# A change to a kernel

A Trainium2 kernel in raw Bass. Each change is traced through the code before it is run; then its result is given, and at the end why.

## The inputs

From the reference program:

~~~python
kernel_name = 'mk_cond_resid_d4_seqx_r4_e3e60c'
~~~

The reference program's inputs, by name, type and shape:

~~~text
x: float32 [8, 256, 1024]
itok_B_0_4: int32 [8]
condB_codebook: float32 [8]
itok_B_0_2: int32 [8]
itok_B_0_7: int32 [8]
L0_cond_weight: float32 [1024, 1024]
L0_cond_lora_A: float32 [5, 1024, 32]
L0_cond_lora_B_w: float32 [1024, 32]
L1_cond_weight: float32 [1024, 1024]
L1_cond_scale_log: float32 [1024, 8, 1]
L1_cond_lora_A: float32 [64, 1024]
L1_cond_lora_B: float32 [1024, 64]
L2_cond_W: float32 [1024, 1024]
L2_cond_lora_A: float32 [5, 1024, 32]
L2_cond_lora_B_w: float32 [1024, 32]
L3_cond_W: float32 [1024, 1024]
L3_cond_Wr: float32 [8, 1024]
L3_cond_A: float32 [8, 16, 1024]
L3_cond_B: float32 [8, 1024, 16]
~~~

## The kernel

This version passes the check below. Parts that the changes do not touch are left out, as marked.

~~~python
from contextlib import ExitStack
from math import factorial
import concourse.bass as bass
from concourse import mybir
ALU = mybir.AluOpType
ACT = mybir.ActivationFunctionType
AX = mybir.AxisListType
F32 = mybir.dt.float32
F32R = mybir.dt.float32r
I32 = mybir.dt.int32
U32 = mybir.dt.uint32
P = 128
LOG2E = 1.4426950408889634
LN2_HIGH = 0.693359375
LN2_LOW = -2.12194440054690583e-4
ROUND = 1.5 * (1 << 23)
EXP_TERMS = 8
EXP_LOW, EXP_HIGH = -87.0, 88.0
BANK = 512
class Chain:
    def __init__(self, eng, sem):
        self.eng, self.sem, self.n = eng, sem, 0
    def __call__(self, instruction):
        instruction.then_inc(self.sem, 1)
        self.n = self.n + 1
        self.eng.wait_ge(self.sem, self.n)
def build(nc, x, lab0, codebook, lab2, lab7, W0, A0, B0, W1, scale_log, A1, B1, W2, A2, B2, W3, Wr, A3, B3, out):
    BATCH, SEQ, D = x.shape
    LABELS, _, R = A0.shape
    R1 = A1.shape[0]
    E, RE, _ = A3.shape
    ER = E * RE
    KT = D // P
    G1 = scale_log.shape[1]
    LEVELS = codebook.shape[0]
    TILES = BATCH * SEQ // P
    PER_BATCH = SEQ // P
    C_H, C_LOGIT, C_LOW2 = D, D + ER, D + ER + E
    C_ALL = C_LOW2 + LABELS * R
    NR = ER + E
    assert (D, PER_BATCH, D // G1, ER, KT, LEVELS, R1, R) == (1024, 2, P, P, 8, 8, 64, 32)
    C_A = D + R
    PASSES = 3 * KT + 2
    B2_PASS, U_PASS = KT - 1, 3 * KT
    HALF = KT // 2
    HD = D // 2
    Q = 32
    QUARTERS = P // Q
    SEL_W, EH, EL, E_PITCH = 2 * R, 2 * R, 2 * R + NR, 2 * R + NR + LABELS * R
    E_W = EL
    STEPS = ("M1", "E1", "E2", "M2", "M4", "M6", "M5", "F11", "M7", "F21", "F22", "M3", "F12")
    LEFT = ("A12", "A11", "A21", "A22", "S3", "S2", "S1", "S4")
    SUMS = ("S1", "S3", "S2", "S4")
    COPIES = ("M1", "M6", "M5", "M7")
    OUTS = ("C11", "C21", "C22", "C12")
    def count(b, names, name, ahead=0):
        return b * len(names) + (ahead * len(names) + names.index(name) + 1)
    RIGHT = (("B11", 0), ("B21", 0), ("T4", 0), ("B11", 1), ("B21", 1), ("T4", 1), ("B11", 2), ("B21", 2), ("T4", 2),
             ("B11", 3), ("T2", 0), ("T1", 0), ("T2", 1), ("T1", 1), ("T2", 2), ("T1", 2), ("B21", 3), ("T4", 3),
             ("T2", 3), ("T1", 3), ("T3", 0), ("T3", 1), ("T3", 2), ("T3", 3), ("B22", 0), ("B22", 1), ("B22", 2),
             ("B22", 3))
    def right_count(op, k):
        return RIGHT.index((op, k)) + 1
    def sum_count(op, k):
        return k + 1 if op == "T1" else HALF + 3 * k + ("T2", "T3", "T4").index(op) + 1
    def thirds(width):
        part = -(-width // 6) * 2 if width < C_ALL else BANK
        return [(n * part, min(width, (n + 1) * part)) for n in range(3)]
    def pass_of(t):
        return t if t < B2_PASS else t + 1 if t < 3 * KT - 1 else t + 2
    def splits(t):
        return t + 1 if t <= 2 * KT else t + 2
    with ExitStack() as ctx:
        def sb(name, shape, dt=F32):
            return ctx.enter_context(nc.sbuf_tensor(name, shape, dt))
        def sem(name):
            return ctx.enter_context(nc.semaphore(name))
# ... lines 78 to 90 left out
        def place(name, at, shape, dt=F32):
            with ExitStack() as spot:
                if at:
                    spot.enter_context(nc.sbuf_tensor(f"{name}_at", [P, at // 4], F32))
                return spot.enter_context(nc.sbuf_tensor(name, shape, dt))
        T_LO = 42240
# ... lines 97 to 121 left out
        def second(w, k):
            return w[:, HALF + k, 0:HD]
        def operand(op, k):
            return {"B11": cm[:, k, 0:HD], "B21": cm[:, HALF + k, 0:HD], "B22": cm[:, HALF + k, HD:D],
                    "T1": t1[:, k], "T2": t2[:, k], "T3": cm[:, k, HD:D], "T4": t4[:, k]}[op]
        def right_lo(op, k):
            return {"B11": cm_lo[:, k, 0:HD], "B21": cm_lo[:, HALF + k, 0:HD], "B22": cm_lo[:, HALF + k, HD:D],
                    "T1": t1_lo[:, k], "T2": t2_lo[:, k], "T3": cm_lo[:, k, HD:D], "T4": t4_lo[:, k]}[op]
        RH_A, RH_B = ("T2", "T1", "T3", "B22"), ("B11", "B21", "T4")
        def right_hi(op, k):
            return rh_b[:, k, RH_B.index(op)] if op in RH_B else rh_a[:, k, RH_A.index(op)]
        xr = [place("xr0", 137984, [P, KT, P]), place("xr1", 146176, [P, KT, P])]
        left_hi = place("left_hi", 171008, [P, 4, HALF, P], F32R)
        left_lo = place("left_lo", 179200, [P, 4, HALF, P], F32R)
        RAW = {"A11": xr[0][:, 0:HALF], "A12": xr[0][:, HALF:KT], "A21": xr[1][:, 0:HALF], "A22": xr[1][:, HALF:KT],
               "S2": xr[0][:, 0:HALF], "S4": xr[0][:, HALF:KT], "S3": xr[1][:, 0:HALF], "S1": xr[1][:, HALF:KT]}
        SLOT = {"A11": 0, "S3": 0, "A12": 1, "S1": 1, "A21": 2, "S2": 2, "A22": 3, "S4": 3}
        parts = [place(f"part{i}", (142080, 144128, 150272, 152320)[i], [P, HD]) for i in range(4)]
        PART_OF = {"M1": 0, "M6": 1, "M5": 2, "M7": 3, "C11": 0, "C12": 1, "C22": 2, "C21": 3}
        a0_raw = place("a0_raw", 154368, [P, KT, LABELS * R])
        sel_raw = place("sel_raw", 159488, [P, KT, 2 * R])
        c_hi, c_lo = place("c_hi", 161536, [P, LABELS * R], F32R), place("c_lo", 162176, [2 * R, LABELS * R], F32R)
        x_st = place("x_st", 195584, [P, D])
        b3_raw = place("b3_raw", 196608, [P, KT, E, RE])
        b3_f, b3_lo = place("b3_f", 199680, [P, D]), place("b3_lo", 199680, [P, D], F32R)
        b3_hi = place("b3_hi", 32768, [P, D], F32R)
        vb_hi, vb_lo = place("vb_hi", 73216, [P, C_LOW2], F32R), place("vb_lo", 77856, [P, C_LOW2], F32R)
        tsel_h, tsel_l = place("tsel_h", 36864, [P, P], F32R), place("tsel_l", 37376, [P, P], F32R)
        vm = [place(f"vm{h}", 37888 + 512 * h, [P, P], F32R) for h in range(2)]
        hgt_h = [place(f"hgt_h{h}", 38912 + 512 * h, [P, P], F32R) for h in range(2)]
        hgt_l = [place(f"hgt_l{h}", 39936 + 512 * h, [P, P], F32R) for h in range(2)]
# ... lines 153 to 155 left out
        top_i = place("top_i", 83392, [P, 8], U32)
        def row(n, rows=slice(0, P), width=D):
            return a_t[rows, n, 0:width]
        a3_st, wr_st, b1_st, b2_st, a1_st = row(6), row(7, slice(0, E)), row(5), row(4, width=KT * R), row(3)
        b1_dup = b1_st.rearrange("p (k u r) -> p k u r", k=KT, u=2)
        b2_raw = b2_st.rearrange("p (k r) -> p k r", k=KT)
        acc = ctx.enter_context(nc.psum_tensor("acc", [P, 2, 3 * BANK], F32))
        aux = ctx.enter_context(nc.psum_tensor("aux", [P, 2 * BANK], F32))
        BANKS = {"X": acc[:, 0, 0:BANK], "E1": acc[:, 0, BANK:BANK + E_W], "Y": acc[:, 0, 2 * BANK:3 * BANK],
                 "W": acc[:, 1, 0:BANK], "Z": acc[:, 1, BANK:2 * BANK], "E2": acc[:, 1, 2 * BANK:2 * BANK + E_W]}
        E_BANK = (BANKS["E1"], BANKS["E2"])
        def aux_at(h, n):
            return aux[:, h * BANK + n * P:h * BANK + (n + 1) * P]
# ... lines 169 to 175 left out
        out_done = [sem(f"out_done{i}") for i in range(4)]
# ... lines 177 to 204 left out
        b3_t, b3_copied, b3_hd, b3_done = sem("b3_t"), sem("b3_copied"), sem("b3_hd"), sem("b3_done")
        bp_part = sem("bp_part")
        bp_added = sem("bp_added")
        vb_hd, vb_done, vb_zero = sem("vb_hd"), sem("vb_done"), sem("vb_zero")
        zeroed, eyed = sem("zeroed"), sem("eyed")
        c_last = sem("c_last")
        t_sum = sem("t_sum")
        r_hd, r_split = sem("r_hd"), sem("r_split")
        e_hd, e_split = sem("e_hd"), sem("e_split")
        sel_ready, tsel_ready = sem("sel_ready"), sem("tsel_ready")
        x_tr = sem("x_tr")
        l_sum, l_hd, l_split = sem("l_sum"), sem("l_hd"), sem("l_split")
        step_done = sem("step_done")
        part_copied = sem("part_copied")
        out_ready = sem("out_ready")
# ... lines 220 to 225 left out
        GLINKS = 10
        WARM, BRIDGE = 14, 16
        E_FIRST, SEL_FIRST = 4, 4
        x_rows = x.rearrange("b s d -> (b s) d")
        out_rows = out.rearrange("b s d -> (b s) d")
        def slices(w):
            return w.rearrange("(k p) i -> p k i", p=P)
        WRITTEN = (tuple(range(KT)), tuple(range(KT)), tuple(reversed(range(KT))))
        def table_count(stage, k):
            return KT * stage + WRITTEN[stage].index(k) + 1
        def read_order(p):
            if p == 2 * KT:
                return tuple(reversed(range(KT)))
            if p == 2 * KT + 1:
                return tuple(reversed(range(KT - 1))) + (KT - 1,)
            return tuple(range(KT))
        def wait_used(eng, p, k):
            at = read_order(p).index(k)
            if at < KT - 1:
                eng.wait_ge(h_used, (KT - 1) * p + at + 1)
            else:
                eng.wait_ge(acc_done, p + 1)
        def a_block(m, ks=slice(0, KT)):
            return a_t[:, ks, 0:D].rearrange("p k (a f) -> p k a f", a=QUARTERS)[:, :, :, bass.ds(m * Q, Q)]
        def quartered(w):
            return w.rearrange("p k (a q) -> p k a q", a=QUARTERS)
        def pair_schedule(eng, pair):
            pair(0, True, True)
            with eng.Fori(1, BATCH - 1) as b:
                pair(b, False, True)
            pair(BATCH - 1, False, False)
        a3_tiles = [(k, min(KT, k + 3)) for k in range(0, KT, 3)]
        def w3_at(k):
            return acc[:, 1, 0:D] if k % 2 else aux[:, :]
        def a3_at(bank, k0, k1):
            return acc[:, min(bank, 1), 2 * BANK:2 * BANK + (k1 - k0) * NR].rearrange("p (k c) -> p k c", k=k1 - k0)
        block = ctx.enter_context(nc.Block())
        @block.sync
        def _(sp):
            def load_w2(t):
                if t >= 2:
                    sp.wait_ge(w_split, splits(t - 2))
                sp.dma_start(w_st[:, t % 2], slices(W2)[:, :, t * P:(t + 1) * P]).then_inc(w_in[t % 2], 16)
            def load_w1(n):
                sp.dma_start(row(n), W1[n * P:(n + 1) * P, :]).then_inc(w1_in[n], 16)
# ... lines 271 to 319 left out
            def load_x(row):
                for a in range(QUARTERS):
                    f0 = a * (D // QUARTERS)
                    sp.dma_start(x_st[a * Q:(a + 1) * Q].rearrange("r (c f) -> r c f", c=QUARTERS),
                                 x_rows[bass.ds(row, P), f0:f0 + D // QUARTERS].rearrange("(c r) f -> r c f", r=Q)
                                 ).then_inc(x_in, 16)
            def store(b, name):
                rows, c0 = b * (2 * P) + (0, P)[name[1] == "2"], (0, HD)[name[2] == "2"]
                sp.wait_ge(out_ready, count(b, OUTS, name))
                sp.dma_start(out_rows[bass.ds(rows, P), c0:c0 + HD],
                             parts[PART_OF[name]][:]).then_inc(out_done[PART_OF[name]], 16)
            sp.wait_ge(b3_t, 1)
            sp.wait_ge(w_split, splits(3 * KT - 1))
            load_x(0)
            sp.wait_ge(x_tr, 2)
            load_x(P)
            sp.wait_ge(x_tr, 4)
            load_x(2 * P)
            def pair_io(b, ahead):
                if ahead > 0:
                    sp.wait_ge(x_tr, b * 4 + 6)
                    load_x(b * (2 * P) + 3 * P)
                store(b, "C11")
                if ahead > 1:
                    sp.wait_ge(x_tr, b * 4 + 8)
                    load_x(b * (2 * P) + 4 * P)
                store(b, "C21")
                store(b, "C22")
                store(b, "C12")
            with sp.Fori(0, BATCH - 2) as b:
                pair_io(b, 2)
            pair_io(BATCH - 2, 1)
            pair_io(BATCH - 1, 0)
            for i in range(4):
                sp.wait_ge(out_done[i], 16 * BATCH)
        @block.gpsimd
        def _(pool):
            def add_eye(tile, m):
                return pool.tensor_tensor(tile[:, m, :], tile[:, m, :], ident[:], ALU.add)
            pool.memset(ident[:], 0.0).then_inc(made, 1)
            pool.wait_ge(made, 1)
# ... lines 361 to 366 left out
            def eye_w2(t):
                pool.wait_ge(w_in[t % 2], 16 * (t // 2 + 1))
                add_eye(w_st[:, t % 2], t).then_inc(w_eye, 1)
            def eye_delta(n):
                pool.wait_ge(v_ready, n + 1)
                at = ldelta[n % 2][:, n * P:(n + 1) * P]
                pool.tensor_tensor(at, at, ident[:], ALU.add).then_inc(ld_eye, 1)
            def eye_w0(k):
                pool.wait_ge(w0_in[k], 32)
                at = w0_raw[:, k, k * P:(k + 1) * P]
                pool.tensor_tensor(at, at, ident[:], ALU.add).then_inc(w0_eye, 1)
            for k in range(KT):
                pool.wait_ge(w3_in[k], 16)
# ... lines 380 to 393 left out
            def label(which, b):
                return pool.value_load(labu[0:1, bass.ds(b + which * BATCH, 1)], min_val=0, max_val=LABELS - 1)
            def select(c, label_, src, c0, ks):
                pool.tensor_copy(sel_raw[:, ks, c:c + R], src[:, ks, bass.ds(label_ * R + c0, R)]).then_inc(sel_ready, 1)
            def select_both(l0, l2, ks=slice(0, KT)):
                select(0, l0, a0_raw, 0, ks)
                select(R, l2, ce, EL, ks)
            def twice(ap, rows):
                return ap.unsqueeze(1).to_broadcast([rows, 2, ap.shape[-1]])
            def mixer(l2):
                for ts, c, rows in ((tsel_h, c_hi, P), (tsel_l, c_lo, 2 * R)):
                    pool.tensor_copy(ts[0:rows].rearrange("p (u c) -> p u c", u=2)[:, :, R:2 * R],
                                     twice(c[0:rows, bass.ds(l2 * R, R)], rows)).then_inc(tsel_ready, 1)
            def left_sum(dst, a, b, op):
                pool.tensor_tensor(RAW[dst], RAW[a], RAW[b], op).then_inc(l_sum, 1)
            def left_sums(b):
                pool.wait_ge(l_split, count(b, LEFT, "A22"))
                pool.sem_inc(room_seen, 1)
                left_sum("S1", "A21", "A22", ALU.add)
                left_sum("S3", "A11", "A21", ALU.subtract)
                pool.wait_ge(l_sum, count(b, SUMS, "S1"))
                pool.sem_inc(room_seen, 1)
                left_sum("S2", "S1", "A11", ALU.subtract)
                pool.wait_ge(l_sum, count(b, SUMS, "S2"))
                pool.sem_inc(room_seen, 1)
                left_sum("S4", "A12", "S2", ALU.subtract)
# ... lines 420 to 448 left out
        def _(act):
            act.sem_inc(acc_free, 2)
            def w_high(t, src, dst=None):
                dst = w_hi[:, t % 2] if dst is None else dst
                act.copy(dst, src).then_inc(w_hi_done, 1)
            def w2_high(t):
                act.wait_ge(w_eye, t + 1)
                w_high(t, w_st[:, t % 2])
# ... lines 457 to 473 left out
            def copy_delta(n):
                act.wait_ge(ld_done, n + 1)
                if n >= 2:
                    act.wait_ge(w1e_done, n - 1)
                act.copy(ldelta[n % 2][:], aux[:, :]).then_inc(ld_ready, 1)
            def normalise(n):
                act.wait_ge(v_ready, n + 1)
                act.wait_ge(tables, 1)
                for gr in range(G1):
                    at = a_t[:, n, gr * P:(gr + 1) * P]
                    act.activation(at, at, ACT.Copy, scale=rscale[:, n, gr:gr + 1]).then_inc(n_ready, 1)
            def evacuate(dst, slot, row0, rows, width):
                parts = thirds(width)
                part = parts[0][1]
                banks = acc[row0:row0 + rows, slot, :].rearrange("p (n c) -> p n c", n=3)
                even = 3 if width == 3 * part else 2
                last = act.copy(dst[:, 0:even * part].rearrange("p (n c) -> p n c", n=even), banks[:, 0:even, 0:part])
                if even == 2:
                    last.then_inc(acc_part, 1)
                    last = act.copy(dst[:, 2 * part:width], banks[:, 2, 0:width - 2 * part])
                last.then_inc(acc_free, 1)
            def w2_step(t):
                act.wait_ge(acc_done, pass_of(t - 2) + 1)
                w2_high(t)
            def w1_high(n):
                act.wait_ge(w1_t, n + 1)
                act.wait_ge(acc_done, pass_of(KT + n - 2) + 1)
                w_high(n, aux[:, :].rearrange("p (k o) -> p k o", k=KT))
            def out_g(m):
                p = pass_of(m)
                act.wait_ge(acc_done, p + 1)
                evacuate(g[:, m, :], p % 2, 0, P, C_LOW2)
            def out_a(n):
                p = pass_of(KT + n)
                act.wait_ge(acc_done, p + 1)
                evacuate(a_t[:, n, :], p % 2, 0, P, C_A)
            def w0_high(k):
                act.wait_ge(w0_eye, k + 1)
                wait_used(act, KT, k)
                act.copy(hg_hi[:, k, 0:C_A], w0_raw[:, k, 0:C_A]).then_inc(split_hi, 1)
# ... lines 514 to 564 left out
            def a_high(t):
                act.wait_ge(acc_done, t)
                w_high(t, a_block(t - 2 * KT), quartered(w_hi[:, t % 2]))
# ... lines 568 to 582 left out
            def out_c(m, slot):
                act.copy(cm[:, m, :], acc[:, slot, 0:D]).then_inc(acc_part, 1)
                act.copy(ce[:, m, EH:], acc[:, slot, 2 * BANK:2 * BANK + E_PITCH - EH]).then_inc(acc_free, 1)
# ... lines 586 to 593 left out
            def left_high(b, name, ahead=0):
                if name[0] == "A":
                    act.wait_ge(x_tr, b * 4 + (ahead * 4 + ("A11", "A12", "A21", "A22").index(name) + 1))
                else:
                    act.wait_ge(l_sum, count(b, SUMS, name))
                act.copy(left_hi[:, SLOT[name]], RAW[name]).then_inc(l_hd, 1)
            def right_high(op, k):
                if op[0] == "T":
                    act.wait_ge(t_sum, sum_count(op, k))
                act.copy(right_hi(op, k), operand(op, k)).then_inc(r_hd, 1)
            def others_high(ks):
                act.copy(e_hi[:, ks, EH:], ce[:, ks, EH:EL]).then_inc(e_hd, 1)
            def sel_high(ks=slice(0, KT)):
                act.copy(e_hi[:, ks, 0:EH], sel_raw[:, ks, :]).then_inc(e_hd, 1)
# ... lines 608 to 651 left out
            def vb_high(half):
                act.copy(vb_hi[half * 2 * R:(half + 1) * 2 * R, :], bp[:, 0:C_LOW2]).then_inc(vb_hd, 1)
            def pair(b, first, ahead):
                def done(name):
                    act.wait_ge(step_done, count(b, STEPS, name))
                def copy_part(name, bank):
                    done(name)
                    if not first:
                        act.wait_ge(out_done[PART_OF[name]], b * 16)
                    act.copy(parts[PART_OF[name]][:], BANKS[bank]).then_inc(part_copied, 1)
                def v_high(h):
                    act.wait_ge(v_tr, b * 2 + (h + 1))
                    act.copy(vt[:], aux_at(h, 0)).then_inc(v_hd, 1)
                def m_high(h):
                    act.wait_ge(mix_done, b * 2 + (h + 1))
                    act.copy(vm[h][:], aux_at(h, 1)).then_inc(m_hd, 1)
                def g_high(h):
                    act.wait_ge(g_tr, b * 2 + (h + 1))
                    act.copy(hgt_h[h][:], aux_at(h, 2)).then_inc(g_hd, 1)
                def exponential(h):
                    act.wait_ge(d_ready, b * 2 + (h + 1))
                    act.activation(gate[:, 24:25], gate[:, 25:26], ACT.Exp).then_inc(e_ready, 1)
# ... lines 674 to 696 left out
                if first:
                    act.copy(b3_hi[:], b3_f[:]).then_inc(b3_hd, 1)
                exponential(1)
                g_high(0)
# ... lines 701 to 704 left out
                    for k in range(HALF):
                        right_high("B22", k)
                if ahead:
                    act.wait_ge(sel_ready, b * 2 + (SEL_FIRST + 2))
                    sel_high()
                copy_part("M5", "Z")
                if ahead:
                    left_high(b, "A12", 1)
                g_high(1)
                copy_part("M7", "X")
                if ahead:
                    left_high(b, "A11", 1)
                    left_high(b, "A21", 1)
                    done("M3")
                    left_high(b, "A22", 1)
            pair_schedule(act, pair)
        @block.vector
        def _(dve):
            link = Chain(dve, dve_chain)
            def w_low(t, src, count, dst=None, high=None):
                dst, high = (w_lo[:, t % 2], w_hi[:, t % 2]) if dst is None else (dst, high)
                dve.wait_ge(w_hi_done, count)
                dve.tensor_tensor(dst, src, high.bitcast(F32), ALU.subtract).then_inc(w_split, 1)
            def w2_low(t):
                w_low(t, w_st[:, t % 2], t + 1)
            for k in range(KT):
# ... lines 731 to 735 left out
                if k in (0, 1):
                    for bank in ((0, 1), (2,))[k]:
                        k0, k1 = a3_tiles[bank]
                        dve.wait_ge(a3_hd, bank + 1)
                        dve.tensor_tensor(hg_lo[:, k0:k1, C_H:C_LOW2], a3_at(bank, k0, k1),
                                          hg_hi[:, k0:k1, C_H:C_LOW2].bitcast(F32), ALU.subtract).then_inc(a3_done, 1)
# ... lines 742 to 757 left out
            def th(j):
                return thr[:, j:j + 1]
# ... lines 760 to 794 left out
            def split_b2():
                dve.wait_ge(b2_hd, 1)
                dve.scalar_tensor_tensor(out=bs[:, :, R:], in0=b2_raw, scalar=0.5, in1=bs[:, :, 0:R].bitcast(F32),
                                         op0=ALU.mult, op1=ALU.subtract).then_inc(b2_done, 1)
# ... lines 799 to 812 left out
            def add_delta(x):
                dve.wait_ge(w1_in[x], 16)
                dve.wait_ge(ld_ready, x + 1)
                dve.tensor_tensor(row(x), row(x), ldelta[x % 2][:], ALU.add).then_inc(v_ready, 1)
            def add_bp(rows, slot, psum_rows, width):
                for bank, (c0, c1) in enumerate(thirds(width)):
                    last = dve.tensor_tensor(bp[rows, c0:c1], acc[psum_rows, slot, bank * BANK:bank * BANK + c1 - c0],
                                             bp[rows, c0:c1], ALU.add)
                    if bank < 2:
                        last.then_inc(bp_part, 1)
                last.then_inc(bp_added, 1)
            def w1_low(n):
                w_low(n, aux[:, :].rearrange("p (k o) -> p k o", k=KT), KT + n + 1)
            def w0_low(k):
                dve.wait_ge(split_hi, KT + k + 1)
                dve.tensor_tensor(hg_lo[:, k, 0:C_A], w0_raw[:, k, 0:C_A], hg_hi[:, k, 0:C_A].bitcast(F32),
                                  ALU.subtract).then_inc(h_ready, 1)
# ... lines 830 to 885 left out
            w1_low(7)
            def a_low(ks, count):
                w_low(0, a_block(0, ks), count, quartered(w_lo[:, 0, ks]), quartered(w_hi[:, 0, ks]))
            a_low(slice(0, KT - 1), 2 * KT + 1)
# ... lines 890 to 902 left out
            with dve.Fori(0, KT // 2 - 1) as i:
                for h in range(2):
                    m = i * 2 + h
                    w_low(h, a_block(m + 2), m + (2 * KT + 4), quartered(w_lo[:, h]), quartered(w_hi[:, h]))
            def add_or_take(dst, a, b, op, sem_):
                dve.tensor_tensor(dst, a, b, op).then_inc(sem_, 1)
            def right_sums(k):
                dve.wait_ge(t_sum, sum_count("T1", k))
                add_or_take(t2[:, k], operand("B22", k), t1[:, k], ALU.subtract, t_sum)
                add_or_take(operand("T3", k), operand("B22", k), operand("T3", k), ALU.subtract, t_sum)
                dve.wait_ge(t_sum, sum_count("T2", k))
                add_or_take(t4[:, k], operand("B21", k), t2[:, k], ALU.subtract, t_sum)
            def right_low(op, k):
                dve.wait_ge(r_hd, right_count(op, k))
                dve.tensor_tensor(right_lo(op, k), operand(op, k), right_hi(op, k).bitcast(F32),
                                  ALU.subtract).then_inc(r_split, 1)
            def others_low(ks, n):
                dve.wait_ge(e_hd, n)
                dve.tensor_tensor(e_lo[:, ks, EH:EL], ce[:, ks, EH:EL], e_hi[:, ks, EH:].bitcast(F32),
                                  ALU.subtract).then_inc(e_split, 1)
            def sel_low(n, ks=slice(0, KT)):
                dve.wait_ge(e_hd, n)
                dve.tensor_tensor(e_lo[:, ks, 0:EH], sel_raw[:, ks, :], e_hi[:, ks, 0:EH].bitcast(F32),
                                  ALU.subtract).then_inc(e_split, 1)
            def x_turn(b, h, ahead=0):
                dve.wait_ge(x_in, b * (32 * QUARTERS) + 16 * QUARTERS * (2 * ahead + h + 1))
                for half in range(2):
                    ks = slice(half * HALF, (half + 1) * HALF)
                    dve.transpose(xr[h].rearrange("p k (c r) -> p c k r", r=Q)[:, :, ks].bitcast(U32),
                                  x_st[:].rearrange("p (c k q) -> p c k q", c=QUARTERS, q=Q)[:, :, ks].bitcast(U32)
                                  ).then_inc(x_tr, 1)
            def left_low(b, name, ahead=0):
                dve.wait_ge(l_hd, count(b, LEFT, name, ahead))
                dve.tensor_tensor(left_lo[:, SLOT[name]], RAW[name], left_hi[:, SLOT[name]].bitcast(F32),
                                  ALU.subtract).then_inc(l_split, 1)
            def left_sums(b):
                dve.wait_ge(x_tr, b * 4 + 4)
                add_or_take(RAW["S1"], RAW["A21"], RAW["A22"], ALU.add, l_sum)
                add_or_take(RAW["S3"], RAW["A11"], RAW["A21"], ALU.subtract, l_sum)
                dve.wait_ge(l_sum, count(b, SUMS, "S1"))
                add_or_take(RAW["S2"], RAW["S1"], RAW["A11"], ALU.subtract, l_sum)
                dve.wait_ge(l_sum, count(b, SUMS, "S2"))
                add_or_take(RAW["S4"], RAW["A12"], RAW["S2"], ALU.subtract, l_sum)
            for k in range(HALF):
                dve.wait_ge(acc_free, 2 + 2 * KT + 2 + k)
                add_or_take(t1[:, k], cm[:, k, HD:D], cm[:, k, 0:HD], ALU.subtract, t_sum)
            for k in range(2):
                dve.wait_ge(acc_free, 2 + 2 * KT + 2 + HALF + k)
                right_sums(k)
            for lead in (R, 3 * R):
                rows = slice(lead, lead + R)
                dve.tensor_copy(c_hi[rows, :].rearrange("p (l c) -> p l c", l=LABELS),
                                ident[rows, rows].unsqueeze(1).to_broadcast([R, LABELS, R])).then_inc(vb_done, 1)
            dve.memset(c_lo[R:2 * R].bitcast(F32), 0.0).then_inc(vb_done, 1)
            dve.wait_ge(acc_done, 3 * KT)
            x_turn(0, 0)
            left_low(0, "A12")
            left_low(0, "A11")
            dve.wait_ge(acc_free, 2 + 3 * KT)
            right_sums(2)
            x_turn(0, 1)
            left_low(0, "A21")
            left_low(0, "A22")
            left_sums(0)
            dve.wait_ge(acc_free, 2 + U_PASS + 1)
            add_bp(slice(0, R), 0, slice(0, R), C_ALL)
            for k in range(3):
# ... lines 970 to 988 left out
            def pair(b, first, ahead):
                def done(name):
                    dve.wait_ge(step_done, count(b, STEPS, name))
                def v_copy(h):
                    done(("E1", "E2")[h])
                    dve.tensor_copy(v_sb[:], E_BANK[h][:, 0:EH].unsqueeze(1).to_broadcast([P, 2, 2 * R])).then_inc(v_out, 1)
                def v_low(h):
                    dve.wait_ge(v_hd, b * 2 + (h + 1))
                    dve.tensor_tensor(vt[2 * R:], aux_at(h, 0)[2 * R:], vt[2 * R:].bitcast(F32),
                                      ALU.subtract).then_inc(v_split, 1)
                def m_low(h):
                    dve.wait_ge(m_hd, b * 2 + (h + 1))
                    dve.tensor_tensor(vm[h][2 * R:], aux_at(h, 1)[2 * R:], vm[h][2 * R:].bitcast(F32),
                                      ALU.subtract).then_inc(m_split, 1)
                def g_low(h):
                    dve.wait_ge(g_hd, b * 2 + (h + 1))
                    dve.tensor_tensor(hgt_l[h][:], aux_at(h, 2), hgt_h[h][:].bitcast(F32),
                                      ALU.subtract).then_inc(g_split, 1)
                lg, top, idx, g0, g1 = (gate[:, 8 * n:8 * n + 8] for n in (0, 1, 2, 4, 5))
                def best_two(h):
                    link.n = b * (2 * GLINKS) + (base + h * GLINKS)
                    dve.wait_ge(r_done, b * 2 + (h + 1))
                    link(dve.tensor_tensor(lg, E_BANK[h][:, EH + ER:EL], bias7[:, b, :], ALU.add))
                    dve.sem_inc(logits_seen, 1)
                    link(dve.max(top, lg))
                    dve.tensor_tensor(gate[:, 25:26], gate[:, 9:10], gate[:, 8:9], ALU.subtract).then_inc(d_ready, 1)
                    link(dve.max_index(top_i[:], top, lg))
                    link(dve.tensor_copy(idx[:, 0:2], top_i[:, 0:2]))
                def gated(h):
                    dve.wait_ge(e_ready, b * 2 + (h + 1))
                    link(dve.tensor_scalar(gate[:, 26:27], gate[:, 24:25], 1.0, 0.5, ALU.add, ALU.mult))
                    link(dve.reciprocal(gate[:, 27:28], gate[:, 26:27]))
                    link(dve.tensor_scalar(gate[:, 28:29], gate[:, 27:28], gate[:, 24:25], None, ALU.mult))
                    link(dve.tensor_scalar(g0, iota_f[:], idx[:, 0:1], gate[:, 27:28], ALU.is_equal, ALU.mult))
                    link(dve.tensor_scalar(g1, iota_f[:], idx[:, 1:2], gate[:, 28:29], ALU.is_equal, ALU.mult))
                    link(dve.tensor_tensor(g0, g0, g1, ALU.add))
                    if h == 1:
                        dve.wait_ge(g_tr, b * 2 + 1)
                    dve.tensor_tensor(hg[:], E_BANK[h][:, EH:EH + ER].rearrange("p (e r) -> p e r", e=E),
                                      g0.unsqueeze(2).to_broadcast([P, E, RE]), ALU.mult).then_inc(hg_ready, 1)
                def out(name, bank, step, copied):
                    done(step)
                    dve.wait_ge(part_copied, count(b, COPIES, copied))
                    part = parts[PART_OF[name]][:]
                    dve.tensor_tensor(part, BANKS[bank], part, ALU.add).then_inc(out_ready, 1)
                v_copy(0)
                left_low(b, "S3")
                if first:
                    right_low("T4", 3)
                v_low(0)
                if first:
# ... lines 1040 to 1049 left out
                m_low(1)
                gated(0)
                if first:
                    right_low("T1", 3)
                left_low(b, "S1")
                best_two(1)
                left_low(b, "S4")
                gated(1)
                if first:
                    dve.wait_ge(b3_hd, 1)
                    dve.tensor_tensor(b3_lo[:], b3_f[:], b3_hi[:].bitcast(F32), ALU.subtract).then_inc(b3_done, 1)
                g_low(0)
                if first:
                    for k in range(HALF):
                        right_low("T3", k)
                if ahead:
                    x_turn(b, 0, 1)
                    sel_low(b + (E_FIRST + 1))
                out("C11", "Y", "F11", "M1")
                if ahead:
                    left_low(b, "A12", 1)
                g_low(1)
                if first:
                    for k in range(HALF):
                        right_low("B22", k)
                if ahead:
                    x_turn(b, 1, 1)
                    left_low(b, "A11", 1)
                out("C21", "W", "F21", "M7")
                if ahead:
                    left_low(b, "A21", 1)
                out("C22", "X", "F22", "M5")
                if ahead:
                    left_low(b, "A22", 1)
                out("C12", "Z", "F12", "M6")
            base = link.n
            pair_schedule(dve, pair)
        @block.tensor
        def _(pe):
            def turn_tile(dst, src):
                return pe.transpose(dst, src, ident[0:src.shape[0], 0:src.shape[0]])
            TABLES = ((hg_hi, hg_lo), (hg_hi, hg_lo), (hc_hi, hc_lo))
            WIDTHS = (C_LOW2, C_A, C_ALL)
            def tile_of(stage, k, at, slot, pairs, banks=(0, 1, 2)):
                pe.wait_ge(h_ready, table_count(stage, k))
                if stage == 2:
                    pe.wait_ge(a2_done, WRITTEN[2].index(k) + 1)
                for n, (a, b) in enumerate(pairs):
                    for bank in banks:
                        c0, c1 = thirds(WIDTHS[stage])[bank]
                        last = pe.matmul(acc[0:a.shape[-1], slot, bank * BANK:bank * BANK + c1 - c0],
                                         a[:, k, :], b[:, k, c0:c1], start=(at == 0 and n == 0),
                                         stop=(at == KT - 1 and n == len(pairs) - 1), skip_group_check=True)
                if 2 in banks:
                    last.then_inc(h_used if at < KT - 1 else acc_done, 1)
            def three_pairs(stage, h):
                hi, lo = TABLES[stage]
                return (w_hi[:, h], hi), (w_hi[:, h], lo), (w_lo[:, h], hi)
            def small_pass(stage, p):
                hi, lo = TABLES[stage]
                for at, k in enumerate(read_order(p)):
                    tile_of(stage, k, at, p % 2, ((bs, hi), (bs[:, :, 0:R], lo)))
            def turn_w3(k):
                pe.wait_ge(w3_eye, k + 1)
                if k >= 2:
                    pe.wait_ge(h_ready, k - 1)
                for n in range(KT):
                    last = turn_tile(w3_at(k)[:, n * P:(n + 1) * P], g[:, n, k * P:(k + 1) * P])
                last.then_inc(w3_t, 1)
# ... lines 1119 to 1122 left out
            def turn_a3(tiles):
                for c0, c1, st in ((0, ER, a3_st), (ER, NR, wr_st)):
                    for bank in tiles:
                        k0, k1 = a3_tiles[bank]
                        for k in range(k0, k1):
                            last = turn_tile(a3_at(bank, k0, k1)[:, k - k0, c0:c1], st[:, k * P:(k + 1) * P])
                last.then_inc(a3_t, 1)
# ... lines 1130 to 1167 left out
            def turn_w1(n):
                pe.wait_ge(w1e_done, n + 1)
                if n in (0, 2, 4):
                    pe.wait_ge(ld_ready, 6 + n // 2)
                else:
                    pe.wait_ge(w_split, splits(KT + n - 1))
                for k in range(KT):
                    last = turn_tile(aux[:, k * P:(k + 1) * P], a_t[:, n, k * P:(k + 1) * P])
                last.then_inc(w1_t, 1)
            DELTA_FIRST = {3: 2, 4: 3, 5: 4, 7: 5}
            DELTA_AT = {(1, 1): 0, (1, 6): 1, (10, 0): 6, (12, 0): 7}
            TURN_W1_AT = {p: (5 if p in (KT + 2, KT + 4) else 3) for p in range(KT, 2 * KT)}
            def one_pass(stage, p, t):
                pe.wait_ge(w_split, splits(t))
                pe.wait_ge(acc_free, p + 1)
                for at, k in enumerate(read_order(p)):
                    if (p, at) in DELTA_AT:
                        delta(DELTA_AT[p, at])
                    if TURN_W1_AT.get(p) == at:
                        turn_w1(p - KT)
                    if at == KT - 1 and p == 2 * KT + 1:
                        pe.wait_ge(w_split, splits(t) + 1)
                    tile_of(stage, k, at, p % 2, three_pairs(stage, t % 2))
# ... lines 1191 to 1217 left out
            one_pass(2, 3 * KT + 1, 3 * KT - 1)
            def three(dst, a, b, start=False, stop=False):
                (ah, al), (bh, bl) = a, b
                for n, (p, q) in enumerate(((ah, bh), (ah, bl), (al, bh))):
                    last = pe.matmul(dst, p, q, start=start and n == 0, stop=stop and n == 2, skip_group_check=True)
                return last
            def pair(b, first, ahead):
                def product(bank, name, op, ks, start=False):
                    slot = SLOT[name]
                    for k in ks:
                        if first:
                            pe.wait_ge(r_split, right_count(op, k))
                        last = three(BANKS[bank], (left_hi[:, slot, k, :], left_lo[:, slot, k, :]),
                                     (right_hi(op, k), right_lo(op, k)), start=start and k == 0)
                    return last
                def others(h, ks):
                    for k in ks:
                        if first:
                            pe.wait_ge(e_split, 2 if k < KT - 1 else E_FIRST)
                        slot = SLOT[(("A11", "A12"), ("A21", "A22"))[h][k // HALF]]
                        last = three(E_BANK[h], (left_hi[:, slot, k % HALF, :], left_lo[:, slot, k % HALF, :]),
                                     (e_hi[:, k, :], e_lo[:, k, 0:E_W]), start=k == 0)
                    return last
                def finish(bank, h, half):
                    cols = slice(half * HD, (half + 1) * HD)
                    pe.matmul(BANKS[bank], vm[h][:], vb_hi[:, cols], start=False, stop=False, skip_group_check=True)
                    pe.matmul(BANKS[bank], vm[h][:], vb_lo[:, cols], start=False, stop=False, skip_group_check=True)
                    three(BANKS[bank], (hgt_h[h][:], hgt_l[h][:]), (b3_hi[:, cols], b3_lo[:, cols]),
                          stop=True).then_inc(step_done, 1)
                def turn_v(h):
                    pe.wait_ge(v_out, b * 2 + (h + 1))
                    turn_tile(aux_at(h, 0), v_sb[:].rearrange("p u c -> p (u c)")).then_inc(v_tr, 1)
                def mix(h):
                    pe.wait_ge(v_split, b * 2 + (h + 1))
                    pe.wait_ge(tsel_ready, b * 2 + 2)
                    pe.matmul(aux_at(h, 1), tsel_h[:], vt[:], start=True, stop=False, skip_group_check=True)
                    pe.matmul(aux_at(h, 1), tsel_l[:], vt[:], start=False, stop=True,
                              skip_group_check=True).then_inc(mix_done, 1)
                def correct_others(h):
                    pe.wait_ge(m_split, b * 2 + (h + 1))
                    if first:
                        pe.wait_ge(vb_hd, 4)
                        pe.wait_ge(vb_done, 5)
                        pe.wait_ge(vb_zero, 1)
                    at = E_BANK[h][:, EH:EL]
                    pe.matmul(at, vm[h][:], vb_hi[:, D:C_LOW2], start=False, stop=False, skip_group_check=True)
                    pe.matmul(at, vm[h][:], vb_lo[:, D:C_LOW2], start=False, stop=True,
                              skip_group_check=True).then_inc(r_done, 1)
                def turn_g(h):
                    pe.wait_ge(hg_ready, b * 2 + (h + 1))
                    turn_tile(aux_at(h, 2), hg[:].rearrange("p e r -> p (e r)")).then_inc(g_tr, 1)
                def wait_left(name):
                    pe.wait_ge(l_split, count(b, LEFT, name))
                def wait_out(name):
                    if not first:
                        pe.wait_ge(out_ready, b * len(OUTS) + (OUTS.index(name) + 1 - len(OUTS)))
# ... lines 1274 to 1304 left out
                mix(1)
                product("W", "A22", "T4", range(1, HALF)).then_inc(step_done, 1)
                correct_others(1)
                wait_left("S2")
                pe.wait_ge(part_copied, count(b, COPIES, "M1"))
                product("X", "S2", "T2", range(3))
                turn_g(0)
                product("X", "S2", "T2", range(3, HALF)).then_inc(step_done, 1)
                wait_left("S1")
                wait_out("C12")
                product("Z", "S1", "T1", range(HALF), start=True).then_inc(step_done, 1)
                pe.wait_ge(g_split, b * 2 + 1)
                if first:
                    pe.wait_ge(b3_done, 1)
                finish("Y", 0, 0)
                pe.wait_ge(part_copied, count(b, COPIES, "M6"))
                product("X", "S3", "T3", range(1))
                turn_g(1)
                product("X", "S3", "T3", range(1, HALF)).then_inc(step_done, 1)
                pe.wait_ge(g_split, b * 2 + 2)
                finish("W", 1, 0)
                pe.wait_ge(part_copied, count(b, COPIES, "M7"))
                finish("X", 1, 1)
                wait_left("S4")
                pe.wait_ge(part_copied, count(b, COPIES, "M5"))
                product("Z", "S4", "B22", range(HALF)).then_inc(step_done, 1)
                finish("Z", 0, 1)
            pair_schedule(pe, pair)
    return nc
_INS = ['x', 'itok_B_0_4', 'condB_codebook', 'itok_B_0_2', 'itok_B_0_7', 'L0_cond_weight', 'L0_cond_lora_A',
        'L0_cond_lora_B_w', 'L1_cond_weight', 'L1_cond_scale_log', 'L1_cond_lora_A', 'L1_cond_lora_B',
        'L2_cond_W', 'L2_cond_lora_A', 'L2_cond_lora_B_w', 'L3_cond_W', 'L3_cond_Wr', 'L3_cond_A', 'L3_cond_B']
def kernel(**inputs):
# ... lines 1338 to 1343 left out
    for name in _INS:
        a = _np.ascontiguousarray(inputs[name])
        arrays[f"in_{name}_dram"] = a
        args.append(nc.dram_tensor(f"in_{name}_dram", a.shape, _mybir.dt.from_np(a.dtype), kind="ExternalInput").ap())
    shape = inputs['x'].shape
    args.append(nc.dram_tensor("out_0_dram", shape, _mybir.dt.float32, kind="ExternalOutput").ap())
# ... lines 1350 to 1353 left out
~~~

## The check

Each version is built for the chip and then run in the instruction-level simulator with its race detector on. The run must end, and the outputs must be finite and agree with the reference within bounds. A version can fail by a data race, a semaphore race, a deadlock, NaN or inf, wrong values, a read of memory that it has not written, or a refusal by the build. The simulator fills memory that was never written with NaN and refuses most reads of bytes that still belong to an earlier tile.

## Change 1, to the kernel above

~~~diff
--- before.py
+++ after.py
@@ -62,7 +62,7 @@
     def right_count(op, k):
         return RIGHT.index((op, k)) + 1
     def sum_count(op, k):
-        return k + 1 if op == "T1" else HALF + 3 * k + ("T2", "T3", "T4").index(op) + 1
+        return k + 1 if op == "T1" else HALF + 3 * k + ("T2", "T4", "T3").index(op) + 1
     def thirds(width):
         part = -(-width // 6) * 2 if width < C_ALL else BANK
         return [(n * part, min(width, (n + 1) * part)) for n in range(3)]
@@ -137,6 +137,7 @@
                "S2": xr[0][:, 0:HALF], "S4": xr[0][:, HALF:KT], "S3": xr[1][:, 0:HALF], "S1": xr[1][:, HALF:KT]}
         SLOT = {"A11": 0, "S3": 0, "A12": 1, "S1": 1, "A21": 2, "S2": 2, "A22": 3, "S4": 3}
         parts = [place(f"part{i}", (142080, 144128, 150272, 152320)[i], [P, HD]) for i in range(4)]
+        HALVES = (slice(0, HD // 2), slice(HD // 2, HD))
         PART_OF = {"M1": 0, "M6": 1, "M5": 2, "M7": 3, "C11": 0, "C12": 1, "C22": 2, "C21": 3}
         a0_raw = place("a0_raw", 154368, [P, KT, LABELS * R])
         sel_raw = place("sel_raw", 159488, [P, KT, 2 * R])
@@ -208,7 +209,7 @@
         vb_hd, vb_done, vb_zero = sem("vb_hd"), sem("vb_done"), sem("vb_zero")
         zeroed, eyed = sem("zeroed"), sem("eyed")
         c_last = sem("c_last")
-        t_sum = sem("t_sum")
+        t_sum, last_sum = sem("t_sum"), sem("last_sum")
         r_hd, r_split = sem("r_hd"), sem("r_split")
         e_hd, e_split = sem("e_hd"), sem("e_split")
         sel_ready, tsel_ready = sem("sel_ready"), sem("tsel_ready")
@@ -323,11 +324,11 @@
                     sp.dma_start(x_st[a * Q:(a + 1) * Q].rearrange("r (c f) -> r c f", c=QUARTERS),
                                  x_rows[bass.ds(row, P), f0:f0 + D // QUARTERS].rearrange("(c r) f -> r c f", r=Q)
                                  ).then_inc(x_in, 16)
-            def store(b, name):
+            def store(b, name, c=slice(0, HD), after=0):
                 rows, c0 = b * (2 * P) + (0, P)[name[1] == "2"], (0, HD)[name[2] == "2"]
-                sp.wait_ge(out_ready, count(b, OUTS, name))
-                sp.dma_start(out_rows[bass.ds(rows, P), c0:c0 + HD],
-                             parts[PART_OF[name]][:]).then_inc(out_done[PART_OF[name]], 16)
+                sp.wait_ge(out_ready, count(b, OUTS, name) + after)
+                sp.dma_start(out_rows[bass.ds(rows, P), c0 + c.start:c0 + c.stop],
+                             parts[PART_OF[name]][:, c]).then_inc(out_done[PART_OF[name]], 16)
             sp.wait_ge(b3_t, 1)
             sp.wait_ge(w_split, splits(3 * KT - 1))
             load_x(0)
@@ -345,13 +346,17 @@
                     load_x(b * (2 * P) + 4 * P)
                 store(b, "C21")
                 store(b, "C22")
-                store(b, "C12")
+                if ahead > 0:
+                    store(b, "C12")
+                else:
+                    for n, c in enumerate(HALVES):
+                        store(b, "C12", c, n)
             with sp.Fori(0, BATCH - 2) as b:
                 pair_io(b, 2)
             pair_io(BATCH - 2, 1)
             pair_io(BATCH - 1, 0)
             for i in range(4):
-                sp.wait_ge(out_done[i], 16 * BATCH)
+                sp.wait_ge(out_done[i], 16 * (BATCH + (i == PART_OF["C12"])))
         @block.gpsimd
         def _(pool):
             def add_eye(tile, m):
@@ -708,9 +713,12 @@
                     act.wait_ge(sel_ready, b * 2 + (SEL_FIRST + 2))
                     sel_high()
                 copy_part("M5", "Z")
+                if first:
+                    g_high(1)
                 if ahead:
                     left_high(b, "A12", 1)
-                g_high(1)
+                if not first:
+                    g_high(1)
                 copy_part("M7", "X")
                 if ahead:
                     left_high(b, "A11", 1)
@@ -909,9 +917,10 @@
             def right_sums(k):
                 dve.wait_ge(t_sum, sum_count("T1", k))
                 add_or_take(t2[:, k], operand("B22", k), t1[:, k], ALU.subtract, t_sum)
-                add_or_take(operand("T3", k), operand("B22", k), operand("T3", k), ALU.subtract, t_sum)
                 dve.wait_ge(t_sum, sum_count("T2", k))
                 add_or_take(t4[:, k], operand("B21", k), t2[:, k], ALU.subtract, t_sum)
+            def third_sum(k):
+                add_or_take(operand("T3", k), operand("B22", k), operand("T3", k), ALU.subtract, t_sum)
             def right_low(op, k):
                 dve.wait_ge(r_hd, right_count(op, k))
                 dve.tensor_tensor(right_lo(op, k), operand(op, k), right_hi(op, k).bitcast(F32),
@@ -949,6 +958,7 @@
             for k in range(2):
                 dve.wait_ge(acc_free, 2 + 2 * KT + 2 + HALF + k)
                 right_sums(k)
+                third_sum(k)
             for lead in (R, 3 * R):
                 rows = slice(lead, lead + R)
                 dve.tensor_copy(c_hi[rows, :].rearrange("p (l c) -> p l c", l=LABELS),
@@ -960,6 +970,7 @@
             left_low(0, "A11")
             dve.wait_ge(acc_free, 2 + 3 * KT)
             right_sums(2)
+            third_sum(2)
             x_turn(0, 1)
             left_low(0, "A21")
             left_low(0, "A22")
@@ -1026,11 +1037,11 @@
                         dve.wait_ge(g_tr, b * 2 + 1)
                     dve.tensor_tensor(hg[:], E_BANK[h][:, EH:EH + ER].rearrange("p (e r) -> p e r", e=E),
                                       g0.unsqueeze(2).to_broadcast([P, E, RE]), ALU.mult).then_inc(hg_ready, 1)
-                def out(name, bank, step, copied):
+                def out(name, bank, step, copied, c=slice(0, HD)):
                     done(step)
                     dve.wait_ge(part_copied, count(b, COPIES, copied))
-                    part = parts[PART_OF[name]][:]
-                    dve.tensor_tensor(part, BANKS[bank], part, ALU.add).then_inc(out_ready, 1)
+                    part = parts[PART_OF[name]][:, c]
+                    dve.tensor_tensor(part, BANKS[bank][:, c], part, ALU.add).then_inc(out_ready, 1)
                 v_copy(0)
                 left_low(b, "S3")
                 if first:
@@ -1053,22 +1064,27 @@
                     right_low("T1", 3)
                 left_low(b, "S1")
                 best_two(1)
-                left_low(b, "S4")
+                if not first:
+                    left_low(b, "S4")
                 gated(1)
+                g_low(0)
                 if first:
                     dve.wait_ge(b3_hd, 1)
                     dve.tensor_tensor(b3_lo[:], b3_f[:], b3_hi[:].bitcast(F32), ALU.subtract).then_inc(b3_done, 1)
-                g_low(0)
-                if first:
+                    third_sum(3)
                     for k in range(HALF):
                         right_low("T3", k)
+                    g_low(1)
+                    left_low(b, "S4")
+                    dve.wait_ge(l_split, count(b, LEFT, "S4"))
                 if ahead:
                     x_turn(b, 0, 1)
                     sel_low(b + (E_FIRST + 1))
                 out("C11", "Y", "F11", "M1")
                 if ahead:
                     left_low(b, "A12", 1)
-                g_low(1)
+                if not first:
+                    g_low(1)
                 if first:
                     for k in range(HALF):
                         right_low("B22", k)
@@ -1078,10 +1094,19 @@
                 out("C21", "W", "F21", "M7")
                 if ahead:
                     left_low(b, "A21", 1)
+                if not ahead:
+                    dve.wait_ge(part_copied, count(b, COPIES, "M5"))
+                    c12 = parts[PART_OF["C12"]][:]
+                    add_or_take(c12, c12, parts[PART_OF["M5"]][:], ALU.add, last_sum)
                 out("C22", "X", "F22", "M5")
                 if ahead:
                     left_low(b, "A22", 1)
-                out("C12", "Z", "F12", "M6")
+                if ahead:
+                    out("C12", "Z", "F12", "M6")
+                else:
+                    dve.wait_ge(last_sum, 1)
+                    out("C12", "Y", "M3", "M6", HALVES[0])
+                    out("C12", "W", "F12", "M6", HALVES[1])
             base = link.n
             pair_schedule(dve, pair)
         @block.tensor
@@ -1222,13 +1247,13 @@
                     last = pe.matmul(dst, p, q, start=start and n == 0, stop=stop and n == 2, skip_group_check=True)
                 return last
             def pair(b, first, ahead):
-                def product(bank, name, op, ks, start=False):
+                def product(bank, name, op, ks, start=False, c=slice(0, HD)):
                     slot = SLOT[name]
                     for k in ks:
                         if first:
                             pe.wait_ge(r_split, right_count(op, k))
-                        last = three(BANKS[bank], (left_hi[:, slot, k, :], left_lo[:, slot, k, :]),
-                                     (right_hi(op, k), right_lo(op, k)), start=start and k == 0)
+                        last = three(BANKS[bank][:, c], (left_hi[:, slot, k, :], left_lo[:, slot, k, :]),
+                                     (right_hi(op, k)[:, c], right_lo(op, k)[:, c]), start=start and k == 0)
                     return last
                 def others(h, ks):
                     for k in ks:
@@ -1238,11 +1263,11 @@
                         last = three(E_BANK[h], (left_hi[:, slot, k % HALF, :], left_lo[:, slot, k % HALF, :]),
                                      (e_hi[:, k, :], e_lo[:, k, 0:E_W]), start=k == 0)
                     return last
-                def finish(bank, h, half):
-                    cols = slice(half * HD, (half + 1) * HD)
-                    pe.matmul(BANKS[bank], vm[h][:], vb_hi[:, cols], start=False, stop=False, skip_group_check=True)
-                    pe.matmul(BANKS[bank], vm[h][:], vb_lo[:, cols], start=False, stop=False, skip_group_check=True)
-                    three(BANKS[bank], (hgt_h[h][:], hgt_l[h][:]), (b3_hi[:, cols], b3_lo[:, cols]),
+                def finish(bank, h, half, c=slice(0, HD)):
+                    cols, at = slice(half * HD + c.start, half * HD + c.stop), BANKS[bank][:, c]
+                    pe.matmul(at, vm[h][:], vb_hi[:, cols], start=False, stop=False, skip_group_check=True)
+                    pe.matmul(at, vm[h][:], vb_lo[:, cols], start=False, stop=False, skip_group_check=True)
+                    three(at, (hgt_h[h][:], hgt_l[h][:]), (b3_hi[:, cols], b3_lo[:, cols]),
                           stop=True).then_inc(step_done, 1)
                 def turn_v(h):
                     pe.wait_ge(v_out, b * 2 + (h + 1))
@@ -1327,8 +1352,14 @@
                 finish("X", 1, 1)
                 wait_left("S4")
                 pe.wait_ge(part_copied, count(b, COPIES, "M5"))
-                product("Z", "S4", "B22", range(HALF)).then_inc(step_done, 1)
-                finish("Z", 0, 1)
+                if ahead:
+                    product("Z", "S4", "B22", range(HALF)).then_inc(step_done, 1)
+                    finish("Z", 0, 1)
+                else:
+                    for bank, c in zip(("Y", "W"), HALVES):
+                        pe.wait_ge(out_ready, count(b, OUTS, "C11" if bank == "Y" else "C21"))
+                        product(bank, "S4", "B22", range(HALF), start=True, c=c)
+                        finish(bank, 0, 1, c)
             pair_schedule(pe, pair)
     return nc
 _INS = ['x', 'itok_B_0_4', 'condB_codebook', 'itok_B_0_2', 'itok_B_0_7', 'L0_cond_weight', 'L0_cond_lora_A',
~~~

### Trace

1. Hunks in order.
- `sum_count`: T3 and T4 exchange places in the numbering of `t_sum`.
- `HALVES` (columns 0:256 and 256:512) and semaphore `last_sum` are new.
- `store` takes a column slice and an `after` offset. The last pair stores C12 in two DMAs, and the final wait on `out_done[1]` is raised by 16.
- ScalarE, first pair: `g_high(1)` moves ahead of `left_high(b, "A12", 1)`.
- VectorE: `third_sum` is split from `right_sums`; it runs for k=0,1,2 where it was, and for k=3 inside the first pair.
- VectorE first pair: `left_low S4` and `g_low(1)` move, and `g_low(0)` goes before the `b3_lo` split.
- VectorE last pair: M5 is added into the C12 part on VectorE, and C12 is read from banks Y and W in halves.
- TensorE: `product` and `finish` take columns; in the last pair S4·B22 goes to Y[0:256] and W[256:512].

2. Numbering of `t_sum`. T1 takes 1..4. For k=0 `right_sums` gives T2=5 and T4=6, then `third_sum(0)` gives 7. The new formula gives 4+0+1=5, T4 6, T3 7. For k=2 the values are 11, 12, 13. For k=3 T2 is 14, T4 15, T3 16. The call `right_sums(3)` lies in left-out lines and the diff adds no `third_sum(3)` beside it, so T3(3) is the last increment, in the pair. All increments come from VectorE in program order. The inner wait `sum_count("T2", k)` is met by the T2 add just issued. T4 does not read T3, so the exchange changes no operand.

3. Does anything need T3(3) before it is now made? `right_high("T3", 3)` waits for 16. VectorE reaches `third_sum(3)` only after `gated(1)`, which waits for `e_ready` 2 from `exponential(1)`. If ScalarE issued the T3 copies before `exponential(1)`, there would be a cycle. The printed order is `b3_hi`, `exponential(1)`, `g_high(0)`, four lines left out, then the loop of `right_high("B22", k)` under a `first` branch. `RIGHT` puts T3 immediately before B22 and after T1(3). The copy of M6 and the T3 loop fit the left-out place. The lines are not printed, so this closes only as far as the `RIGHT` order supports it. The data itself stays alive: `right_low("T3", k)` reads the same `cm[:, k, HD:D]` later anyway.

4. First pair, circular waits. VectorE: `gated(1)`, `g_low(0)`, `b3_lo`, `third_sum(3)`, T3 splits, `g_low(1)`, S4, `x_turn`.
- `g_low(0)` needs `g_hd` 1: ScalarE `g_high(0)` after `exponential(1)`. That needs `d_ready` 2 from `best_two(1)` and `g_tr` 1 from `turn_g(0)`, which `gated(1)` has already waited for. `b3_hi` is issued before `exponential(1)`.
- TensorE next: Z from S1·T1 (S1 and T1(3) already split), `g_split` 1, `b3_done` 1, finish Y, `part_copied` of M6, T3(0), `turn_g(1)`. None of these needs VectorE work beyond the T3 splits.
- `g_low(1)` needs `g_high(1)`: ScalarE has B22 highs, `sel_high`, `copy_part("M5", "Z")` before it. M5 is the Z product, already reached. `sel_ready` 6 comes from GpSimd, whose body is partly left out.
- `left_high(b, "A12", 1)` needs the `x_turn` that now comes after `g_low(1)`. With the old ScalarE order this would be a cycle; the hunk places `g_high(1)` first when `first`, which removes it.

5. S4 in the first pair. Its split is the eighth of `LEFT`, S1 the seventh; S4 still comes after S1 and before the next A12, so `l_split` counts hold. TensorE wants S4 only after finish X. `x_turn(b, 0, 1)` overwrites `xr[0]`, which holds S4's raw values in its second half. VectorE waits for `l_split` of S4 before that, and the ScalarE reader is finished because `left_low` waited on `l_hd`. For b≥1 the order of S4, `g_low(0)` and `g_low(1)` is as before.

6. Left slots. `left_high A12` writes slot 1 (S1); `copy_part("M5")` has waited for M5, the last reader of S1. A11 writes slot 0 after M7. Those waits stay ahead of the writes.

7. Last pair arithmetic. Formerly Z held S1·T1, then gained S4·B22 and the finish terms, and C12 = Z + M6. Now C12 part (index 1, M6) gains part 2 (M5), then adds S4·B22 and `finish(bank, 0, 1, c)`. In `finish`, half 1 with c=0:256 gives columns 512:768 of `vb_hi` and `b3_hi`; c=256:512 gives 768:1024. `right_hi(op, k)[:, c]` is [P, 256] and the output is 256 columns in one bank. The sum is the same.

8. Accumulation bits. `start=True` at k=0 clears the bits of bank Y over 128 partitions; the old C11 there is dead once read. Only columns 0:256 are written and read. The same holds for W at 256:512. No other group is open in those banks.

9. Ordering on PSUM. TensorE waits for `out_ready` at C11 before writing Y, and at C21 before W. VectorE then reads Y after M3 and W after F12. The `step_done` count is still two increments at the tail: finish Y is M3, finish W is F12. While VectorE reads Y, TensorE writes W, another bank; the Trainium skill ties collisions to one bank and quadrant.

10. Parts. The M5 add waits for `part_copied` of M5, third in `COPIES`, so M6, second and from the same ScalarE order, has landed too. C22 then overwrites part 2 after the add read it, both on VectorE. Is that write-after-read ordered? The Trainium skill states the next VectorE op does not start until the pipe empties, with only read-after-write left unsafe; in-place `left_sums` (S3 over A21 after S1 read it) has the same form. The read of `c12` waits for `last_sum` 1, which is incremented once, outside any loop.

11. Does the last pair block? VectorE's C22 needs F22; TensorE does finish X before asking for C11 and C21, which VectorE produces without later TensorE work. C12 halves need M3 and F12, whose only new waits are for those. No cycle.

12. Stores. `out_ready` rises five times in the last pair; the halves wait for count 4B and 4B+1 with B=BATCH. Each DMA reads only its finished half. `out_done[1]` reaches 16·(BATCH+1), the exact final wait. Earlier ScalarE waits at `b * 16` are unaffected. SBUF grows by nothing.

13. Weighing. No printed line gives a fault. The riskiest new ordering is `third_sum(3)` deferred behind `gated(1)` and `g_low(1)` ahead of `x_turn`; the moved `g_high(1)` under `first` closes the latter, and the former rests on the T3 highs lying just before the B22 loop. The riskiest new access is Y reused for C12, closed by the `out_ready` wait. The forecast is a pass.

Verdict before the run: it passes the check (chance of passing: 80 in 100).

### Result

The version passed the check. It also gave the right result on a Trainium2 chip.

## Why change 1 passed

A near version failed with a data race:

~~~text
PsumBankConflict: PSUM bank conflict (core 0): DVE READ(acc) and the earlier PE WRITE(acc) both use PSUM bank 4, partitions 0-31, and nothing orders them: the earlier instruction is PE instruction #3375 and engine DVE is only synchronized with PE instructions through #3358.
Prior Instruction I-4977 :  PE Matmult out=[dt.float32@acc_set+2304:[[3072, 128], [1, 256]]] in=[dt.float32r@b3_hi_set+768:[[1024, 128], [1, 256]], dt.float32r@hgt_l0_set:[[128, 128], [1, 128]]] start_tensor_calc=False stop_tensor_calc=True tile_size=(128, 128) tile_position=(0, 0)  update:S[step_done]++1
[cut]
~~~

From that version to this one:

~~~diff
--- before.py
+++ after.py
@@ -210,5 +210,5 @@
         zeroed, eyed = sem("zeroed"), sem("eyed")
         c_last = sem("c_last")
-        t_sum = sem("t_sum")
+        t_sum, last_sum = sem("t_sum"), sem("last_sum")
         r_hd, r_split = sem("r_hd"), sem("r_split")
         e_hd, e_split = sem("e_hd"), sem("e_split")
@@ -1095,4 +1095,8 @@
                 if ahead:
                     left_low(b, "A21", 1)
+                if not ahead:
+                    dve.wait_ge(part_copied, count(b, COPIES, "M5"))
+                    c12 = parts[PART_OF["C12"]][:]
+                    add_or_take(c12, c12, parts[PART_OF["M5"]][:], ALU.add, last_sum)
                 out("C22", "X", "F22", "M5")
                 if ahead:
@@ -1101,6 +1105,7 @@
                     out("C12", "Z", "F12", "M6")
                 else:
-                    out("C12", "Z", "M3", "M6", HALVES[0])
-                    out("C12", "Z", "F12", "M6", HALVES[1])
+                    dve.wait_ge(last_sum, 1)
+                    out("C12", "Y", "M3", "M6", HALVES[0])
+                    out("C12", "W", "F12", "M6", HALVES[1])
             base = link.n
             pair_schedule(dve, pair)
@@ -1352,7 +1357,8 @@
                     finish("Z", 0, 1)
                 else:
-                    for c in HALVES:
-                        product("Z", "S4", "B22", range(HALF), c=c)
-                        finish("Z", 0, 1, c)
+                    for bank, c in zip(("Y", "W"), HALVES):
+                        pe.wait_ge(out_ready, count(b, OUTS, "C11" if bank == "Y" else "C21"))
+                        product(bank, "S4", "B22", range(HALF), start=True, c=c)
+                        finish(bank, 0, 1, c)
             pair_schedule(pe, pair)
     return nc
~~~

The place most easily broken is the last pair's C12. It is drained in two halves while TensorE is still computing the second half. In the near version both halves stayed in Z. VectorE read Z after "M3" while TensorE was filling Z's other columns.

The message fits that pair. Bank 4 is Z, and `acc_set+2304` is 4·512+256, Z's second half. One half takes 12 `product` matmuls plus 5 in `finish`, so 17. #3358 plus 17 is #3375, the last matmul of the second half, reading `b3_hi_set+768`. VectorE's wait on M3 covers only #3358, and disjoint columns do not help. The Trainium skill states that two engines on one bank and quadrant collide even at different addresses; the message applies the same rule.

This version gives the halves separate banks through `zip(("Y", "W"), HALVES)` and reads `out("C12", "Y", "M3", "M6", HALVES[0])`, then W after "F12". Reuse of those banks is ordered by `pe.wait_ge(out_ready, count(b, OUTS, "C11" if bank == "Y" else "C21"))`. `start=True` begins fresh groups there, so the S1·T1 term that Z held now arrives from the copied M5 part, added under `last_sum`.

The trace in hindsight. The forecast was right. Step 9 decided it: TensorE waits for C11 and C21, and the halves are read from different banks, which is exactly what the near version lacked. Steps 7, 8 and 12 recount correctly (columns 512:768 and 768:1024, five `out_ready` increments, BATCH+1 stores).

Step 10 is false in "the next VectorE op does not start until the pipe empties, with only read-after-write left unsafe": the Trainium skill adds that a next op that is not held starts earlier, and it does not call read-after-write the only hazard. The write over part 2 is accepted by the run.

Step 3 rested on left-out ScalarE lines and the `RIGHT` order, and step 4 partly on left-out GpSimd lines; the passing run settles both for this version.

To carry over. When a result is drained in column halves while TensorE continues, check that each half lies in its own PSUM bank, and that a reused bank is awaited by its last reader's increment; disjoint columns of one bank are not enough.
